# A change to a kernel

A Trainium2 kernel in raw Bass. Each change is traced through the code before it is run; then its result is given, and at the end why.

## The inputs

The reference program's inputs, by name, type and shape:

~~~text
x: float32 [32, 112, 256]
ctx_768: float32 [32, 375, 192]
L0_xattn_Wq: float32 [256, 1024]
L0_xattn_Wkv: float32 [192, 2048]
L0_xattn_Wproj: float32 [1024, 256]
L0_xattn_bproj: float32 [256]
L0_ffn_gate_w: float32 [256, 8]
L0_ffn_gate_up_w: float32 [8, 256, 1024]
L0_ffn_down_w: float32 [8, 512, 256]
~~~

## The kernel

This version passes the check below. Parts that the changes do not touch are left out, as marked.

~~~python
from contextlib import ExitStack
import numpy as np
import concourse.bass as bass
from concourse import mybir
from concourse.alu_op_type import AluOpType as ALU
F32 = mybir.dt.float32
F32R = mybir.dt.float32r
BF16 = mybir.dt.bfloat16
I32 = mybir.dt.int32
U32 = mybir.dt.uint32
ACT = mybir.ActivationFunctionType
AX = mybir.AxisListType
B, LQ, C = 32, 112, 256
LKV, CTX = 375, 192
H, DK = 16, 64
HD = H * DK
P = 128
NP = B // 2
KT, KR = 3, LKV // 3
LKE = LKV + 1
NJ = HD // P
HB = H // 2
CT = CTX - P
EPS = 1e-5
SCALE = DK ** -0.5
E, FF = 8, 512
TOK = B * LQ
CAP = TOK // P * P
# ... lines 29 to 34 stand in the diff
    out = []
    if step == 0 and odd:
        out += [("xT", 0), ("xT", 1)]
    if step % 2 == 1:
        out.append(("K", step // 2))
        if odd:
            out.append(("q", step // 2))
    if step in (2, 4, 6):
        out.append(("V", (1, step // 2 - 1)))
    if step in (10, 12, 14):
        out.append(("V", (0, step // 2 - 5)))
    if step == 8:
        out += [("yT", 0), ("yT", 1)]
    return [(odd, step, kind, a) for kind, a in out]
# ... lines 49 to 55 left out
class Ahead:
    def __init__(self, i):
        self.items = START if i is None else LAST if isinstance(i, int) and i == NP - 1 else PAIR
        k = 0 if i is None else i
        base = 0 if i is None else 1
        self.first = i is None
# ... lines 62 to 65 left out
    def at(self, odd, step):
# ... lines 67 to 83 left out
def known(v):
    return isinstance(v, int)
def there(v, end):
    return not known(v) or 0 <= v < end
def over_pairs(eng, body, first=1, end=NP - 1, tail=True):
    for i in range(first):
        body(i)
    with eng.Fori(first, end) as i:
        body(i)
    for i in range(end, NP):
# ... lines 94 to 107 stand in the diff
    return t[b] if known(b) else t[bass.ds(b, 1)].rearrange("o q c -> (o q) c")
def attention_and_experts(nc, x, ctx_in, Wq, Wkv, Wproj, bproj, gate_w, gate_up_w, down_w, out):
    x2_dram = nc.dram_tensor("x2_scratch", [B, LQ, C], F32).ap()
    bins = nc.dram_tensor("bins", [E * STRIDE + IDLE * P, C], F32).ap()
    y_dram = nc.dram_tensor("expert_rows", [NT * P, C], F32).ap()
    with ExitStack() as stack:
        base = (nc.sbuf_base + 63) // 64 * 64
        size = (nc.sbuf_usable_end - base) // 64 * 64 - 64
        stack.enter_context(nc.sbuf_tensor("arena", [P, size // 4], F32))
        place = {"at": base + 64}
        def sb(name, shape, dt):
            bytes_ = int(np.prod(shape[1:])) * (2 if dt == BF16 else 4)
            t = nc.alloc_sbuf_tensor_at(name, shape, dt, offset=place["at"])
            place["at"] += (bytes_ + 31) // 32 * 32
            assert place["at"] <= base + size, name
# ... lines 123 to 129 stand in the diff
        iota_e = sb("iota_e", [P, E], F32)
        le_mask = sb("le_mask", [P, E, E], F32)
        iota_tile = sb("iota_tile", [P, CAP // P], F32)
        iota_t = sb("iota_t", [P, NT], F32)
        iota_p = sb("iota_p", [P, E], F32)
        zero = sb("zero", [P, C], F32)
        running = sb("running", [P, E], F32)
        choice = sb("choice", [LQ, B, 2], F32)
        rank = sb("rank", [LQ, B, 2], F32)
# ... lines 139 to 147 stand in the diff
        WkvH = sb("WkvH", [P, 2 * HD], F32R)
        WkvL = sb("WkvL", [P, 2 * HD], F32R)
        WkvT = sb("WkvT", [P, 2 * HD], F32R)
        WkvU = sb("WkvU", [CT, 2 * HD], F32R)
        WpH = sb("WpH", [P, NJ, C], F32R)
        WpL = sb("WpL", [P, NJ, C], F32R)
        gw = sb("gw", [P, 2, E], F32)
        bias = sb("bias", [LQ, C], F32)
# ... lines 156 to 182 left out
        hn = sb("hn", [LQ, 2, C], F32)
# ... lines 184 to 195 left out
        bin_at = sb("bin_at", [LQ, E], F32)
        picked = sb("picked", [LQ, 2, E], F32)
        rank2 = sb("rank2", [LQ, 2], F32)
# ... lines 199 to 214 stand in the diff
        t_ee = sb("t_ee", [P, E, E], F32)
        cum = sb("cum", [P, E], F32)
        cum_ex = sb("cum_ex", [P, E], F32)
        t_te = sb("t_te", [P, NT, E], F32)
        t_tc = sb("t_tc", [P, NT, E], F32)
        e_of = sb("e_of", [P, NT], F32)
        prev = sb("prev", [P, NT], F32)
        within = sb("within", [P, NT], F32)
# ... lines 223 to 233 stand in the diff
        down_ps = banks[6:8]
        raw_in = [sem(f"raw_in{k}") for k in range(2)]
        small_in = sem("small_in")
        consts = sem("consts")
        passed = sem("passed")
        w_hi, w_lo = sem("w_hi"), sem("w_lo")
# ... lines 240 to 251 left out
        proj_made, x2_done, x2_out = sem("proj_made"), sem("x2_done"), [sem("x2_out0"), sem("x2_out1")]
# ... lines 253 to 256 left out
        logits_made, top_neg, gates_done = sem("logits_made"), sem("top_neg"), sem("gates_done")
        top_done, topi_done, topf_done = sem("top_done"), sem("topi_done"), sem("topf_done")
        onehot_done, chosen_done = sem("onehot_done"), sem("chosen_done")
        counts_made, binat_done, running_done = sem("counts_made"), sem("binat_done"), sem("running_done")
        picked_done, rank_done, row_done = sem("picked_done"), sem("rank_done"), sem("row_done")
        tsum_done, tinv_done = sem("tsum_done"), sem("tinv_done")
        kept = sem("kept")
# ... lines 264 to 283 stand in the diff
        def _(sp):
            def load_y(b, slot):
                rows = ctx_in[b:b + 1] if known(b) else ctx_in[bass.ds(b, 1)]
                rows = rows.rearrange("o (k p) c -> p (o k) c", p=KR)
                sp.dma_start(y_sb[:, slot, :, 0:CTX], rows).then_inc(y_in[slot], 16)
                sp.dma_start(y_sb[:, slot, :, CTX:2 * P], rows[:, :, P:CTX]).then_inc(y_in[slot], 16)
            def load_x(pair):
                rows = x[bass.ds(2 * pair, 2)] if not known(pair) else x[2 * pair:2 * pair + 2]
                sp.dma_start(x_sb[:], rows.rearrange("b q c -> q b c")).then_inc(x_in, 16)
            sp.sem_inc(x2_out[1], 16)
            load_y(0, 0)
            sp.dma_start(raw[:, 0, :], Wkv[0:P, :]).then_inc(raw_in[0], 16)
            load_x(0)
            sp.dma_start(raw[0:CT, 1, :], Wkv[P:CTX, :]).then_inc(raw_in[1], 16)
            sp.dma_start(raw[CT:P, 1, :], Wkv[P:CTX, :]).then_inc(raw_in[1], 16)
            load_y(1, 1)
            sp.dma_start(gw[:], gate_w.rearrange("(k p) e -> p k e", p=P)).then_inc(small_in, 16)
            sp.dma_start(bias[:], bproj.rearrange("(o c) -> o c", o=1).to_broadcast([LQ, C])).then_inc(small_in, 16)
            sp.wait_ge(w_lo, 1)
            sp.dma_start(raw[:, 0, :], Wq.rearrange("(k p) n -> p k n", p=P)).then_inc(raw_in[0], 16)
            sp.wait_ge(w_lo, 2)
            sp.dma_start(raw[:, 1, :], Wproj.rearrange("(k p) n -> p k n", p=P)).then_inc(raw_in[1], 16)
# ... lines 306 to 312 left out
            sp.wait_ge(consts, 1)
            for k in range(IDLE):
                r = E * STRIDE + k * P
# ... lines 316 to 321 stand in the diff
                        if not known(b) or b >= 2:
                            sp.wait_ge(xb_done, b - 1)
                        sp.dma_start(x_res[:, odd, :], dram_at(x, b)).then_inc(xres_in[odd], 16)
                    if there(b - 1, B):
                        sp.wait_ge(x2_done, b)
                        sp.dma_start(dram_at(x2_dram, b - 1), x2[:, 1 - odd, :]).then_inc(x2_out[1 - odd], 16)
                    if not known(i) or i + 2 < NP:
                        sp.wait_ge(made, a.made(a.find(odd, "yT", 1)))
                        load_y(b + 4, odd)
                    if odd and (not known(i) or i + 2 < NP):
                        sp.wait_ge(xn_done, 2 * (i + 2))
                        load_x(i + 2)
            over_pairs(sp, pair, 1, NP - 2)
            sp.wait_ge(plan, N_PLAN)
            sp.wait_ge(counts_made, B)
            sp.wait_ge(gates_done, B)
            sp.wait_ge(x2_out[0], 16 * NP)
# ... lines 339 to 385 stand in the diff
            pool.memset(ident[:], 0.0).then_inc(consts, 1)
            pool.memset(before[:], 1.0).then_inc(consts, 1)
            pool.memset(ones[:], 1.0).then_inc(consts, 1)
# ... lines 389 to 394 stand in the diff
                      allow_small_or_imprecise_dtypes=True).then_inc(consts, 1)
            pool.iota(iota_tile[:], [[P, CAP // P]], base=0, channel_multiplier=0,
                      allow_small_or_imprecise_dtypes=True).then_inc(consts, 1)
            pool.iota(iota_t[:], [[1, NT]], base=0, channel_multiplier=0,
                      allow_small_or_imprecise_dtypes=True).then_inc(consts, 1)
            pool.iota(iota_p[:], [[STRIDE, E]], base=0, channel_multiplier=1,
                      allow_small_or_imprecise_dtypes=True).then_inc(consts, 1)
            pool.wait_ge(consts, N_CONSTS - 3)
            pool.affine_select(out=ident[:], in_=ident[:], compare_op=ALU.not_equal, fill=1.0, base=0,
                               pattern=[[-1, P]], channel_multiplier=1).then_inc(consts, 1)
            pool.affine_select(out=before[:], in_=before[:], compare_op=ALU.is_gt, fill=0.0, base=0,
                               pattern=[[1, LQ]], channel_multiplier=-1).then_inc(consts, 1)
            pool.affine_select(out=le_mask[:], in_=le_mask[:], compare_op=ALU.is_ge, fill=0.0, base=0,
                               pattern=[[1, E], [-1, E]], channel_multiplier=0).then_inc(consts, 1)
            def norm_x(pair):
# ... lines 410 to 419 left out
                for r in range(2):
                    pool.tensor_scalar(xn[:, r, :], x_sb[:, r, :], mv1[:, r, 0:1], std1[:, r, 1:2],
                                       ALU.subtract, ALU.mult).then_inc(xn_done, 1)
            norm_x(0)
            def scatter(b, slot):
                pool.wait_ge(row_done, b + 1)
                pool.sem_inc(passed, 1)
# ... lines 427 to 432 stand in the diff
                    if there(b, B):
                        pool.wait_ge(xres_in[odd], 16 * (i + 1))
                        if known(b) and b == 0:
# ... lines 436 to 441 left out
                    if there(b - 1, B):
# ... lines 443 to 447 left out
                        if not known(b) or b >= 3:
                            pool.wait_ge(scattered[1 - odd], 32 * (i - 1 + odd))
                        pool.wait_ge(rs2, b)
                        pool.sem_inc(passed, 1)
                        pool.tensor_scalar(hn[:, 1 - odd, :], x2[:, 1 - odd, :], mv2[:, 0:1], std2[:, 1:2],
# ... lines 453 to 491 stand in the diff
                act.wait_ge(raw_in[slot], 16 * loads)
                nc.scalar.mul(dst, raw[:, slot, :], scale).then_inc(w_hi, 1)
            def evacuate(a, k):
                odd, step, kind, arg = a.items[k]
                src = A_ps[a.bank(k)]
                act.wait_ge(made, a.made(k))
                if kind == "V":
                    half, t = arg
                    nc.scalar.copy(V[:, t, half * 512:half * 512 + 512], src[0:KR, :]).then_inc(v_done, 1)
                elif kind == "K":
                    nc.scalar.copy(K_h[:, arg, :], src[:, 0:LKE]).then_inc(hi_done, 1)
                elif kind == "q":
                    nc.scalar.copy(q_h[:, arg, :], src[:, 0:2 * LQ]).then_inc(hi_done, 1)
                elif kind == "yT":
                    slot = 0 if step < 0 else odd
                    dst = (yA_h if arg == 0 else yB)[:, slot, 0:LKV]
                    nc.scalar.copy(dst, src[:, 0:LKV]).then_inc(hi_done, 1)
                else:
                    nc.scalar.copy(xT_h[:, :, arg * LQ:arg * LQ + LQ],
                                   src[:, 0:2 * LQ].rearrange("p (k q) -> p k q", k=2)).then_inc(hi_done, 1)
# ... lines 512 to 522 left out
            def pair(i):
                a = Ahead(i) if there(i, NP) else None
                for odd in (0, 1):
                    b = 2 * i + odd
                    for s in range(H):
# ... lines 528 to 537 left out
                        if s % 2 == 1 and there(g - 1, B * H):
# ... lines 539 to 541 left out
                            nc.scalar.copy(probT[:, 0, :], PT_ps[0][0:KR, 0:KT * LQ]).then_inc(probT_even, 1)
                        if s in (3, 11) and there(b - (s == 3), B):
                            half = s == 3
                            n = 2 * (b - half) + half
                            act.wait_ge(OT_made, n + 1)
                            nc.scalar.copy(OT_h[:, 4 * half:4 * half + 4, :].rearrange("p j q -> p (j q)"),
                                           C_ps[:, 0:4 * LQ]).then_inc(OT_hi, 1)
                        if s == 13 and there(b - 1, B):
                            act.wait_ge(top_neg, b)
                            nc.scalar.activation(gates[:], C_ps[0:LQ, 0:E], ACT.Exp,
# ... lines 552 to 575 stand in the diff
                dve.wait_ge(x_in, 16 * (pair + 1))
                if not known(pair) or pair > 0:
                    dve.wait_ge(xn_done, 2 * pair)
# ... lines 579 to 584 left out
            def low_part(a, k):
                odd, step, kind, arg = a.items[k]
                if kind == "V":
                    return
                src = A_ps[a.bank(k)]
# ... lines 590 to 594 left out
                elif kind == "yT":
                    slot = 0 if step < 0 else odd
# ... lines 597 to 603 left out
                nc.vector.tensor_tensor(lo, ps, hi.bitcast(F32), ALU.subtract).then_inc(lo_done, 1)
# ... lines 605 to 609 left out
            nc.vector.tensor_tensor(WkvL[:], raw[:, 0, :], WkvH[:].bitcast(F32), ALU.subtract).then_inc(w_lo, 1)
            dve.wait_ge(w_hi, 2)
            nc.vector.tensor_tensor(WkvU[:], raw[0:CT, 1, :], WkvT[0:CT, :].bitcast(F32), ALU.subtract).then_inc(w_lo, 1)
# ... lines 613 to 615 left out
            nc.vector.scalar_tensor_tensor(WqL[:].rearrange("p k n -> p (k n)"), raw[:, 0, :], SCALE,
                                           WqH[:].rearrange("p k n -> p (k n)").bitcast(F32),
                                           ALU.mult, ALU.subtract).then_inc(w_lo, 1)
# ... lines 619 to 621 left out
            nc.vector.tensor_tensor(WpL[:].rearrange("p k n -> p (k n)"), raw[:, 1, :],
                                    WpH[:].rearrange("p k n -> p (k n)").bitcast(F32), ALU.subtract).then_inc(w_lo, 1)
            def normalise(n, k):
# ... lines 625 to 628 left out
                nc.vector.tensor_tensor(O_sb[:, k * 512:k * 512 + 512].rearrange("p (h d) -> p h d", h=HB),
                                        O_ps[0:LQ, :].rearrange("p (h d) -> p h d", h=HB),
                                        inv_sum[:].unsqueeze(2).to_broadcast([LQ, HB, DK]),
                                        ALU.mult).then_inc(O_done, 1)
            def residual(i, b, slot):
                dve.wait_ge(proj_made, b + 1)
                dve.wait_ge(xb_done, b + 1)
                if not known(b) or b >= 2:
                    dve.wait_ge(x2_out[slot], 16 * i)
                nc.vector.tensor_tensor(x2[:, slot, :], C_ps[0:LQ, 0:C], x_bias[:, slot, :], ALU.add).then_inc(x2_done, 1)
                dve.wait_ge(x2_done, b + 1)
                nc.vector.bn_stats(stat2[:], x2[:, slot, :]).then_inc(st2, 1)
# ... lines 641 to 643 left out
            def choose(b):
                dve.wait_ge(gates_done, b + 1)
# ... lines 646 to 664 left out
            def assign(b, slot):
# ... lines 666 to 669 left out
                nc.vector.tensor_tensor(picked[:], onehot[:], bin_at[:].unsqueeze(1).to_broadcast([LQ, 2, E]),
                                        ALU.mult).then_inc(picked_done, 1)
# ... lines 672 to 674 left out
                nc.vector.scalar_tensor_tensor(bin_row[:, slot, :], top_f[:], float(STRIDE), rank2[:],
                                               ALU.mult, ALU.add).then_inc(row_done, 1)
                nc.vector.tensor_copy(row_at(rank, b), rank2[:]).then_inc(kept, 1)
                nc.vector.tensor_copy(row_at(choice, b), top_f[:]).then_inc(kept, 1)
            def pair(i):
                a = Ahead(i) if there(i, NP) else None
                for odd in (0, 1):
                    b = 2 * i + odd
                    for s in range(H):
# ... lines 684 to 699 left out
                        if s in (3, 11) and there(b - (s == 3), B):
                            half = int(s == 3)
                            dve.wait_ge(OT_hi, 2 * (b - half) + half + 1)
                            nc.vector.tensor_tensor(OT_l[:, 4 * half:4 * half + 4, :].rearrange("p j q -> p (j q)"),
                                                    C_ps[:, 0:4 * LQ],
                                                    OT_h[:, 4 * half:4 * half + 4, :].rearrange("p j q -> p (j q)").bitcast(F32),
                                                    ALU.subtract).then_inc(OT_lo, 1)
# ... lines 707 to 726 left out
            def step(ins):
                done[0] += 1
                ins.then_inc(plan, 1)
                dve.wait_ge(plan, done[0])
            dve.wait_ge(running_done, B)
            dve.wait_ge(kept, 3 * B)
            step(nc.vector.tensor_tensor(pad_row[:], iota_p[:], running[:], ALU.add))
            step(nc.vector.tensor_tensor(t_cmp[:], running[:].unsqueeze(2).to_broadcast([P, E, CAP // P]),
                                         iota_tile[:].unsqueeze(1).to_broadcast([P, E, CAP // P]), ALU.is_gt))
            step(nc.vector.tensor_reduce(n_tiles[:], t_cmp[:], AX.X, ALU.add))
            step(nc.vector.tensor_tensor(t_ee[:], n_tiles[:].unsqueeze(1).to_broadcast([P, E, E]), le_mask[:], ALU.mult))
            step(nc.vector.tensor_reduce(cum[:], t_ee[:], AX.X, ALU.add))
            step(nc.vector.tensor_tensor(cum_ex[:], cum[:], n_tiles[:], ALU.subtract))
            step(nc.vector.tensor_tensor(t_te[:], cum[:].unsqueeze(1).to_broadcast([P, NT, E]),
                                         iota_t[:].unsqueeze(2).to_broadcast([P, NT, E]), ALU.is_le))
            step(nc.vector.tensor_reduce(e_of[:], t_te[:], AX.X, ALU.add))
            step(nc.vector.tensor_tensor(t_tc[:], t_te[:], cum[:].unsqueeze(1).to_broadcast([P, NT, E]), ALU.mult))
            step(nc.vector.tensor_reduce(prev[:], t_tc[:], AX.X, ALU.max))
# ... lines 745 to 751 stand in the diff
            step(nc.vector.tensor_tensor(t_bc[:], t_be[:], cum_ex[0:LQ, :].unsqueeze(1).to_broadcast([LQ, 2 * B, E]), ALU.mult))
            step(nc.vector.tensor_reduce(first_tile[:], t_bc[:], AX.X, ALU.add))
# ... lines 754 to 778 stand in the diff
                    nc.vector.scalar_tensor_tensor(g_sum[:, s, :], g_rows[:, s, 0, :], w[:, 0:1], g_x[:, s, :],
                                                   ALU.mult, ALU.add).then_inc(gsum_done, 1)
                    dve.wait_ge(gsum_done, b + 1)
                    if not known(i) or i > 0:
# ... lines 783 to 791 stand in the diff
            def split_product(dst, pairs):
                todo = [(w, m) for wh, wl, mh, ml in pairs for w, m in ((wh, mh), (wh, ml), (wl, mh))]
                for n, (w, m) in enumerate(todo):
                    last = mm(dst, w, m, start=n == 0, stop=n == len(todo) - 1)
                return last
            def make(a, k, pair):
                odd, step, kind, arg = a.items[k]
                dst = A_ps[a.bank(k)]
                if not a.first or k >= 2:
# ... lines 801 to 807 left out
                slot = 1 - odd
                if kind == "yT":
                    slot = 0 if step < 0 else odd
                    pe.wait_ge(y_in[slot], 32 * (1 if a.first else pair + 2))
                    for t in range(KT):
                        last = nc.tensor.transpose(dst[:, t * KR:t * KR + KR], y_sb[:, slot, t, arg * P:arg * P + P],
                                                   ident[0:KR, 0:KR])
                elif kind == "xT":
                    pe.wait_ge(xn_done, 2 * (0 if a.first else pair + 1) + arg + 1)
                    for t in range(2):
                        last = nc.tensor.transpose(dst[:, t * LQ:t * LQ + LQ], xn[:, arg, t * P:t * P + P],
                                                   ident[0:LQ, 0:LQ])
                elif kind == "K":
# ... lines 821 to 823 left out
                    last = product_ctx(dst[:, 0:LKE], c, slot, slice(0, LKE), True)
                elif kind == "q":
                    if arg == 0:
                        pe.wait_ge(lo_done, a.split(a.find(1, "xT", 1)))
                        if a.first:
                            pe.wait_ge(w_lo, 3)
                    c = slice(arg * P, arg * P + P)
                    last = split_product(dst[:, 0:2 * LQ], [(WqH[:, t, c], WqL[:, t, c], xT_h[:, t, :], xT_l[:, t, :])
                                                            for t in range(2)])
                else:
                    half, t = arg
                    if half:
                        slot = odd
                    c = slice(HD + half * 512, HD + half * 512 + 512)
                    last = product_ctx(dst[0:KR, :], c, slot, slice(t * KR, t * KR + KR), False)
                last.then_inc(made, 1)
            def product_ctx(dst, c, slot, rows, weights_stay):
# ... lines 841 to 843 left out
                for n, (w, y) in enumerate(todo):
                    last = mm(dst, w if weights_stay else y, y if weights_stay else w,
# ... lines 846 to 853 left out
            pe.wait_ge(consts, N_CONSTS)
            a = Ahead(None)
            for k in range(len(a.items)):
                if k == 4:
                    pe.wait_ge(w_lo, 2)
                make(a, k, None)
            def scores(a, i, odd, s, g):
# ... lines 861 to 868 left out
                rows = slice(r * DK, r * DK + DK)
# ... lines 870 to 872 left out
            def turn_prob(i, odd, s, g):
# ... lines 874 to 877 left out
                for t in range(KT):
                    last = nc.tensor.transpose(PT_ps[k][0:KR, t * LQ:t * LQ + LQ],
                                               prob[:, k, t * KR:t * KR + KR], ident[0:LQ, 0:LQ])
                last.then_inc(probT_made, 1)
            def weigh(a, i, odd, s, g):
# ... lines 883 to 893 left out
                for t in range(KT):
                    last = mm(O_ps[0:LQ, head % HB * DK:head % HB * DK + DK], probT[:, k, t * LQ:t * LQ + LQ],
                              V[:, t, head * DK:head * DK + DK], start=t == 0, stop=t == KT - 1)
                last.then_inc(pv_made, 1)
            def turn_O(half):
                for j in range(4):
                    last = nc.tensor.transpose(C_ps[:, j * LQ:j * LQ + LQ],
                                               O_sb[:, (4 * half + j) * P:(4 * half + j) * P + P], ident[0:LQ, 0:LQ])
                last.then_inc(OT_made, 1)
            def after_attention(b, s, odd):
                if s == 1 and there(b - 2, B):
                    pe.wait_ge(chosen_done, b - 1)
                    pe.wait_ge(gates_done, b - 1)
                    mm(C_ps[0:LQ, 0:E], before[:], chosen[:], start=True, stop=True)
                    mm(C_ps[:, E:2 * E], ones[:], chosen[:], start=True, stop=True).then_inc(counts_made, 1)
# ... lines 909 to 913 left out
                if s == 5 and there(b - 1, B):
                    pe.wait_ge(OT_lo, 2 * b)
                    if known(b) and b == 1:
                        pe.wait_ge(w_lo, 4)
                    split_product(C_ps[0:LQ, 0:C], [(OT_h[:, j, :], OT_l[:, j, :], WpH[:, j, :], WpL[:, j, :])
                                                    for j in range(NJ)]).then_inc(proj_made, 1)
                if s == 8 and there(b - 1, B):
                    pe.wait_ge(x2_done, b)
                    pe.wait_ge(hn_done, b)
                    for t in range(2):
                        last = nc.tensor.transpose(C_ps[:, t * LQ:t * LQ + LQ], hn[:, 1 - odd, t * P:t * P + P],
                                                   ident[0:LQ, 0:LQ])
                    last.then_inc(hnT_made, 1)
# ... lines 927 to 931 left out
                if s == 13 and there(b - 1, B):
# ... lines 933 to 937 left out
                    for t in range(2):
                        last = mm(C_ps[0:LQ, 0:E], hnT[:, t, :], gw[:, t, :], start=t == 0, stop=t == 1)
                    last.then_inc(logits_made, 1)
            def pair(i):
                a = Ahead(i) if there(i, NP) else None
                for odd in (0, 1):
                    b = 2 * i + odd
                    for s in range(H):
# ... lines 946 to 948 left out
                        for k in (a.at(odd, s) if a else ()):
# ... lines 950 to 952 left out
                        after_attention(b, s, odd)
                        if there(g - 2, B * H):
                            weigh(a, i, odd, s, g - 2)
# ... lines 956 to 1008 stand in the diff
    from concourse import bacc
    from concourse.bass_utils import run_bass_kernel_spmd
    nc = bacc.Bacc("TRN2", target_bir_lowering=False, num_devices=1)
# ... lines 1012 to 1016 left out
    out = nc.dram_tensor("out", (B, LQ, C), F32, kind="ExternalOutput").ap()
# ... lines 1018 to 1020 left out
~~~

## The check

Each version is built for the chip and then run in the instruction-level simulator with its race detector on. The run must end, and the outputs must be finite and agree with the reference within bounds. A version can fail by a data race, a semaphore race, a deadlock, NaN or inf, wrong values, a read of memory that it has not written, or a refusal by the build. The simulator fills memory that was never written with NaN and refuses most reads of bytes that still belong to an earlier tile.

## Change 1, to the kernel above

~~~diff
--- before.py
+++ after.py
@@ -29,6 +29,7 @@
 assert CAP == TOK
 STRIDE = CAP + P
 NT = (2 * TOK + E * (P - 1)) // P
+assert NT % 4 == 3
 IDLE = NT - 2 * TOK // P
 FJ = FF // P
 def ahead(odd, step):
@@ -94,14 +95,11 @@
         body(i)
     if tail:
         body(NP)
-def over_tiles(eng, body):
-    for t in range(4):
-        body(t // 2, t, t % 2)
-    with eng.Fori(2, NT // 2) as i:
-        for k in range(2):
-            body(i, 2 * i + k, k)
-    body(NT // 2, NT - 1, 0)
-    body(NT // 2, NT, 1)
+def over_tiles(body_of, eng):
+    body_of(0)
+    with eng.Fori(1, NT // 4) as i:
+        body_of(i)
+    body_of(NT // 4)
 def row_at(t, b):
     return t[:, b, :] if known(b) else t[:, bass.ds(b, 1), :].rearrange("p o k -> p (o k)")
 def dram_at(t, b):
@@ -123,7 +121,6 @@
             return t
         def sem(name):
             return stack.enter_context(nc.semaphore(name))
-        raw = sb("raw", [P, 2, 2048], F32)
         ident = sb("ident", [P, P], F32)
         before = sb("before", [LQ, LQ], BF16)
         ones = sb("ones", [LQ, P], BF16)
@@ -139,9 +136,11 @@
         share = sb("share", [LQ, B, 2], F32)
         row_of = sb("row_of", [LQ, B, 2], I32)
         tile_row = sb("tile_row", [P, NT], I32)
-        tile_expert = sb("tile_expert", [P, NT], I32)
-        row_now = sb("row_now", [LQ, 2, 2], I32)
+        tile_expert = sb("tile_expert", [P, NT + 5], I32)
+        row_now = sb("row_now", [LQ, 4, 2], I32)
         pad_row = sb("pad_row", [P, E], I32)
+        wgu_at = place["at"]
+        raw = sb("raw", [P, 2, 2 * 2 * FF], F32)
         shared_from = place["at"]
         WqH = sb("WqH", [P, 2, HD], F32R)
         WqL = sb("WqL", [P, 2, HD], F32R)
@@ -199,16 +198,25 @@
         bin_row = sb("bin_row", [LQ, 2, 2], I32)
         top_sum = sb("top_sum", [LQ, 1], F32)
         inv_top = sb("inv_top", [LQ, 1], F32)
-        place["at"] = shared_from
-        Wd = sb("Wd", [P, E, FJ, C], F32)
+        part1_end = place["at"]
+        wd_at = base + size - E * FJ * C * 4
+        early = -(-(part1_end - wd_at) // (FJ * C * 4))
+        place["at"] = wgu_at
         Wgu = sb("Wgu", [P, E, 2, 2, 2 * FF], F32R)
-        h_in = sb("h_in", [P, 2, C], F32)
-        hT_h = sb("hT_h", [P, 2, P], F32R)
-        hT_l = sb("hT_l", [P, 2, P], F32R)
+        h_in = sb("h_in", [P, 4, C], F32)
+        hT_h = sb("hT_h", [P, 2, 2, P], F32R)
+        hT_l = sb("hT_l", [P, 2, 2, P], F32R)
         silu = sb("silu", [P, FF], F32)
         hid = sb("hid", [P, FF], F32)
         hidT = sb("hidT", [P, FJ, P], F32)
         y_out = sb("y_out", [P, 2, C], F32)
+        g_rows = sb("g_rows", [LQ, 4, 2, C], F32)
+        g_x = sb("g_x", [LQ, 4, C], F32)
+        g_sum = sb("g_sum", [LQ, 4, C], F32)
+        g_out = sb("g_out", [LQ, 4, C], F32)
+        assert place["at"] <= wd_at
+        place["at"] = wd_at
+        Wd = sb("Wd", [P, E, FJ, C], F32)
         place["at"] = shared_from
         t_cmp = sb("t_cmp", [P, E, CAP // P], F32)
         n_tiles = sb("n_tiles", [P, E], F32)
@@ -223,11 +231,6 @@
         t_be = sb("t_be", [LQ, 2 * B, E], F32)
         t_bc = sb("t_bc", [LQ, 2 * B, E], F32)
         first_tile = sb("first_tile", [LQ, 2 * B], F32)
-        place["at"] = shared_from
-        g_rows = sb("g_rows", [LQ, 2, 2, C], F32)
-        g_x = sb("g_x", [LQ, 2, C], F32)
-        g_sum = sb("g_sum", [LQ, 2, C], F32)
-        g_out = sb("g_out", [LQ, 2, C], F32)
         banks = [stack.enter_context(nc.psum_tensor(f"bank{k}", [P, 512], F32)) for k in range(8)]
         S_ps, PT_ps, A_ps, O_ps, C_ps = banks[0:2], banks[2:4], banks[4:6], banks[6], banks[7]
         gate_ps, up_ps, hT_ps, hidT_ps = banks[0:2], banks[2:4], banks[4], banks[5]
@@ -264,20 +267,20 @@
         scattered = [sem("scattered0"), sem("scattered1")]
         idle_out, pads_out = sem("idle_out"), sem("pads_out")
         plan = sem("plan")
-        wd_in = sem("wd_in")
-        wgu_raw = [sem("wgu_raw0"), sem("wgu_raw1")]
+        wd_early, wd_in = sem("wd_early"), sem("wd_in")
+        wgu_raw = [sem(f"wgu_raw{e}") for e in range(E)]
         wgu_hi, wgu_lo = sem("wgu_hi"), sem("wgu_lo")
-        h_in_ld = [sem("h_in0"), sem("h_in1")]
+        h_in_ld = [sem(f"h_in{k}") for k in range(4)]
         hT_made, hT_hi, hT_lo = sem("hT_made"), sem("hT_hi"), sem("hT_lo")
         gate_made, up_made, silu_done, hid_done = sem("gate_made"), sem("up_made"), sem("silu_done"), sem("hid_done")
         hidT_made, hidT_done, down_made, y_done = sem("hidT_made"), sem("hidT_done"), sem("down_made"), sem("y_done")
         y_store = [sem("y_store0"), sem("y_store1")]
-        g_in = [sem("g_in0"), sem("g_in1")]
-        gx_in = [sem("gx_in0"), sem("gx_in1")]
+        g_in = [sem(f"g_in{k}") for k in range(4)]
+        gx_in = [sem(f"gx_in{k}") for k in range(4)]
         row_ready = sem("row_ready")
         gsum_done, gout_done = sem("gsum_done"), sem("gout_done")
-        out_store = [sem("out_store0"), sem("out_store1")]
-        N_CONSTS = 17
+        out_store = [sem(f"out_store{k}") for k in range(4)]
+        N_CONSTS = 18
         N_PLAN = 18
         block = stack.enter_context(nc.Block())
         @block.sync
@@ -316,6 +319,12 @@
                 sp.dma_start(bins[r:r + P, :], zero[:]).then_inc(idle_out, 16)
             def pair(i):
                 a = Ahead(i)
+                if known(i) and i == NP - 2:
+                    sp.wait_ge(w_lo, 4)
+                    sp.dma_start(raw[:, 1, :].rearrange("p (k n) -> p k n", k=2),
+                                 gate_up_w[0].rearrange("(k p) n -> p k n", p=P)).then_inc(wgu_raw[0], 16)
+                    sp.dma_start(Wd[:, early:E].rearrange("p e k n -> p (e k) n"),
+                                 down_w[early:E].rearrange("e (k p) n -> p (e k) n", p=P)).then_inc(wd_early, 16)
                 for odd in (0, 1):
                     b = 2 * i + odd
                     if there(b, B):
@@ -339,47 +348,42 @@
             sp.wait_ge(x2_out[1], 16 * NP + 16)
             sp.wait_ge(scattered[0], 32 * NP)
             sp.wait_ge(scattered[1], 32 * NP)
-            for e in range(E):
-                if e >= 2:
-                    sp.wait_ge(wgu_lo, e - 1)
-                sp.dma_start(raw[:, e % 2, :].rearrange("p (k n) -> p k n", k=2),
-                             gate_up_w[e].rearrange("(k p) n -> p k n", p=P)).then_inc(wgu_raw[e % 2], 16)
-                sp.dma_start(Wd[:, e], down_w[e].rearrange("(k p) n -> p k n", p=P)).then_inc(wd_in, 16)
-                if e == 0:
-                    sp.wait_ge(pads_out, 16 * E)
-                    sp.wait_ge(idle_out, 16 * IDLE)
+            sp.wait_ge(pads_out, 16 * E)
+            sp.wait_ge(idle_out, 16 * IDLE)
             def load_rows(t, slot):
                 r = sp.value_load(tile_row[0:1, t:t + 1] if known(t) else tile_row[0:1, bass.ds(t, 1)],
                                   min_val=0, max_val=E * STRIDE + (IDLE - 1) * P)
                 sp.dma_start(h_in[:, slot, :], bins[bass.ds(r, P), :]).then_inc(h_in_ld[slot], 16)
-            load_rows(0, 0)
-            def tile(i, t, k):
-                if there(t + 1, NT):
-                    if not known(t) or t >= 1:
-                        sp.wait_ge(hT_made, t)
-                    load_rows(t + 1, 1 - k)
-                if there(t - 1, NT):
-                    sp.wait_ge(y_done, t)
-                    rows = y_dram[(t - 1) * P:t * P, :] if known(t) else y_dram[bass.ds(t * P - P, P), :]
-                    sp.dma_start(rows, y_out[:, 1 - k, :]).then_inc(y_store[1 - k], 16)
-            over_tiles(sp, tile)
-            for k in range(2):
-                sp.wait_ge(y_store[k], 16 * ((NT + 1 - k) // 2))
-            def last_pair(i):
-                for k in range(2):
-                    b = 2 * i + k
-                    if not known(i) or i > 0:
-                        sp.wait_ge(gsum_done, b - 1)
-                    sp.dma_start(g_x[:, k, :], dram_at(x2_dram, b)).then_inc(gx_in[k], 16)
-                for k in range(2):
-                    b = 2 * i + k
+            def load_x2(b, slot):
+                sp.dma_start(g_x[:, slot, :], dram_at(x2_dram, b)).then_inc(gx_in[slot], 16)
+            for t in range(3):
+                load_rows(t, t)
+            for b in range(4):
+                load_x2(b, b)
+            def four_tiles(i):
+                for k in range(4):
+                    t = 4 * i + k
+                    if there(t + 3, NT):
+                        if not known(t) or t >= 1:
+                            sp.wait_ge(hT_made, t)
+                        load_rows(t + 3, (k + 3) % 4)
+                    if there(t - 1, NT):
+                        sp.wait_ge(y_done, t)
+                        rows = y_dram[(t - 1) * P:t * P, :] if known(t) else y_dram[bass.ds(t * P - P, P), :]
+                        sp.dma_start(rows, y_out[:, (k + 1) % 2, :]).then_inc(y_store[(k + 1) % 2], 16)
+            over_tiles(four_tiles, sp)
+            def last_four(i):
+                for k in range(4):
+                    b = 4 * i + k
                     sp.wait_ge(gout_done, b + 1)
                     sp.dma_start(dram_at(out, b), g_out[:, k, :]).then_inc(out_store[k], 16)
-            last_pair(0)
-            with sp.Fori(1, NP) as i:
-                last_pair(i)
-            for k in range(2):
-                sp.wait_ge(out_store[k], 16 * NP)
+                    if not known(i) or i < B // 4 - 1:
+                        load_x2(b + 4, k)
+            with sp.Fori(0, B // 4 - 1) as i:
+                last_four(i)
+            last_four(B // 4 - 1)
+            for k in range(4):
+                sp.wait_ge(out_store[k], 16 * (B // 4))
         @block.gpsimd
         def _(pool):
             pool.memset(zero[:], 0.0).then_inc(consts, 1)
@@ -389,6 +393,7 @@
             pool.memset(le_mask[:], 1.0).then_inc(consts, 1)
             pool.memset(minus_half[:], -0.5).then_inc(consts, 1)
             pool.memset(running[:], 0.0).then_inc(consts, 1)
+            pool.memset(tile_expert[:], 0).then_inc(consts, 1)
             for t in (yA_h, yA_l, yB):
                 pool.memset(t[:, :, LKV:LKE].bitcast(F32), 0.0).then_inc(consts, 1)
             pool.iota(iota_e[:], [[1, E]], base=0, channel_multiplier=0,
@@ -427,6 +432,12 @@
                 for k in range(2):
                     pool.indirect_dma_start(bins, bass.IndirectOffsetOnAxis(ap=bin_row[:, slot, k:k + 1], axis=0),
                                             hn[:, slot, :], None).then_inc(scattered[slot], 16)
+            def split_expert(e):
+                pool.wait_ge(wgu_raw[e], 16)
+                pool.tensor_copy(Wgu[:, e, 0], Wgu[:, e, 1].bitcast(F32)).then_inc(wgu_hi, 1)
+                pool.wait_ge(wgu_hi, e + 1)
+                pool.tensor_tensor(Wgu[:, e, 1], Wgu[:, e, 1].bitcast(F32), Wgu[:, e, 0].bitcast(F32),
+                                   ALU.subtract).then_inc(wgu_lo, 1)
             def pair(i):
                 for odd in (0, 1):
                     b = 2 * i + odd
@@ -453,39 +464,32 @@
                                            ALU.subtract, ALU.mult).then_inc(hn_done, 1)
                     if not odd and (not known(i) or i + 1 < NP):
                         norm_x(i + 1)
+                    if known(i) and i == NP - 1 and not odd:
+                        split_expert(0)
             over_pairs(pool, pair, 2)
             pool.wait_ge(plan, 1)
             for e in range(E):
                 pool.indirect_dma_start(bins, bass.IndirectOffsetOnAxis(ap=pad_row[:, e:e + 1], axis=0),
                                         zero[:], None).then_inc(pads_out, 16)
-            pool.wait_ge(plan, N_PLAN)
-            pool.wait_ge(counts_made, B)
-            pool.wait_ge(gates_done, B)
-            for k in range(2):
-                pool.wait_ge(scattered[k], 32 * NP)
-            for e in range(E):
-                pool.wait_ge(wgu_raw[e % 2], 16 * (e // 2 + 1))
-                src = raw[:, e % 2, :].rearrange("p (k n) -> p k n", k=2)
-                pool.tensor_copy(Wgu[:, e, 0], src).then_inc(wgu_hi, 1)
-                pool.wait_ge(wgu_hi, e + 1)
-                pool.tensor_tensor(Wgu[:, e, 1], src, Wgu[:, e, 0].bitcast(F32), ALU.subtract).then_inc(wgu_lo, 1)
+            for e in range(1, E):
+                split_expert(e)
             for k in range(2):
                 pool.wait_ge(y_store[k], 16 * ((NT + 1 - k) // 2))
-            def last_pair(i):
-                for s in range(2):
-                    b = 2 * i + s
+            def last_four(i):
+                for s in range(4):
+                    b = 4 * i + s
                     if not known(i) or i > 0:
                         pool.wait_ge(g_in[s], 32 * i)
-                        pool.wait_ge(gout_done, b - 1)
+                        pool.wait_ge(gout_done, b - 3)
                     pool.tensor_copy(row_now[:, s, :], row_at(row_of, b)).then_inc(row_ready, 1)
                     pool.wait_ge(row_ready, b + 1)
                     pool.sem_inc(passed, 1)
                     for k in range(2):
                         pool.indirect_dma_start(g_rows[:, s, k, :], None, y_dram,
                                                 bass.IndirectOffsetOnAxis(ap=row_now[:, s, k:k + 1], axis=0)).then_inc(g_in[s], 16)
-            last_pair(0)
-            with pool.Fori(1, NP) as i:
-                last_pair(i)
+            last_four(0)
+            with pool.Fori(1, B // 4) as i:
+                last_four(i)
         @block.scalar
         def _(act):
             def hi_of_weight(dst, slot, loads, scale=1.0):
@@ -552,24 +556,36 @@
                                                  bias=neg_top[:, 0:1]).then_inc(gates_done, 1)
             over_pairs(act, pair)
             act.wait_ge(plan, N_PLAN)
-            def hi_of_rows(t):
+            act.wait_ge(counts_made, B)
+            act.wait_ge(x2_out[0], 16 * NP)
+            act.wait_ge(x2_out[1], 16 * NP + 16)
+            act.wait_ge(scattered[0], 32 * NP)
+            act.wait_ge(scattered[1], 32 * NP)
+            act.dma_start(Wd[:, 0:early].rearrange("p e k n -> p (e k) n"),
+                          down_w[0:early].rearrange("e (k p) n -> p (e k) n", p=P)).then_inc(wd_in, 16)
+            for e in range(1, E):
+                act.dma_start(Wgu[:, e, 1].bitcast(F32),
+                              gate_up_w[e].rearrange("(k p) n -> p k n", p=P)).then_inc(wgu_raw[e], 16)
+            def hi_of_rows(t, slot):
                 act.wait_ge(hT_made, t + 1)
-                nc.scalar.copy(hT_h[:].rearrange("p k n -> p (k n)"), hT_ps[:, 0:2 * P]).then_inc(hT_hi, 1)
-            hi_of_rows(0)
-            def tile(i, t, k):
-                if there(t, NT):
-                    act.wait_ge(gate_made, t + 1)
-                    if not known(t) or t >= 1:
-                        act.wait_ge(hid_done, t)
-                    nc.scalar.activation(silu[:], gate_ps[k][:], ACT.Silu).then_inc(silu_done, 1)
-                if there(t + 1, NT):
-                    hi_of_rows(t + 1)
-                if there(t - 1, NT):
-                    act.wait_ge(down_made, t)
-                    if not known(t) or t >= 3:
-                        act.wait_ge(y_store[1 - k], 16 * (i - 1 + k))
-                    nc.scalar.copy(y_out[:, 1 - k, :], down_ps[1 - k][:, 0:C]).then_inc(y_done, 1)
-            over_tiles(act, tile)
+                nc.scalar.copy(hT_h[:, slot].rearrange("p k n -> p (k n)"), hT_ps[:, 0:2 * P]).then_inc(hT_hi, 1)
+            hi_of_rows(0, 0)
+            def four_tiles(i):
+                for k in range(4):
+                    t = 4 * i + k
+                    if there(t, NT):
+                        act.wait_ge(gate_made, t + 1)
+                        if not known(t) or t >= 1:
+                            act.wait_ge(hid_done, t)
+                        nc.scalar.activation(silu[:], gate_ps[k % 2][:], ACT.Silu).then_inc(silu_done, 1)
+                    if there(t + 1, NT):
+                        hi_of_rows(t + 1, (k + 1) % 2)
+                    if there(t - 1, NT):
+                        act.wait_ge(down_made, t)
+                        if not known(t) or t >= 3:
+                            act.wait_ge(y_store[(k + 1) % 2], 16 * (2 * i + (k - 1) // 2))
+                        nc.scalar.copy(y_out[:, (k + 1) % 2, :], down_ps[(k + 1) % 2][:, 0:C]).then_inc(y_done, 1)
+            over_tiles(four_tiles, act)
         @block.vector
         def _(dve):
             def norm_x(pair):
@@ -745,7 +761,7 @@
             step(nc.vector.tensor_tensor(within[:], iota_t[:], prev[:], ALU.subtract))
             step(nc.vector.tensor_scalar(within[:], within[:], float(P), None, ALU.mult))
             step(nc.vector.scalar_tensor_tensor(tile_row[:], e_of[:], float(STRIDE), within[:], ALU.mult, ALU.add))
-            step(nc.vector.tensor_scalar(tile_expert[:], e_of[:], float(E - 1), None, ALU.min))
+            step(nc.vector.tensor_scalar(tile_expert[:, 1:NT + 1], e_of[:], float(E - 1), None, ALU.min))
             choices = choice[:].rearrange("p b k -> p (b k)")
             step(nc.vector.tensor_tensor(t_be[:], choices.unsqueeze(2).to_broadcast([LQ, 2 * B, E]),
                                          iota_e[0:LQ, :].unsqueeze(1).to_broadcast([LQ, 2 * B, E]), ALU.is_equal))
@@ -754,25 +770,28 @@
             step(nc.vector.scalar_tensor_tensor(row_of[:].rearrange("p b k -> p (b k)"), first_tile[:], float(P),
                                                 rank[:].rearrange("p b k -> p (b k)"), ALU.mult, ALU.add))
             assert done[0] == N_PLAN
-            def lo_of_rows(t):
+            def lo_of_rows(t, slot):
                 dve.wait_ge(hT_hi, t + 1)
-                nc.vector.tensor_tensor(hT_l[:].rearrange("p k n -> p (k n)"), hT_ps[:, 0:2 * P],
-                                        hT_h[:].rearrange("p k n -> p (k n)").bitcast(F32), ALU.subtract).then_inc(hT_lo, 1)
-            lo_of_rows(0)
-            def tile(i, t, k):
-                if there(t - 1, NT):
-                    dve.wait_ge(hidT_made, t)
-                    nc.vector.tensor_copy(hidT[:].rearrange("p j n -> p (j n)"), hidT_ps[:]).then_inc(hidT_done, 1)
-                if there(t, NT):
-                    dve.wait_ge(silu_done, t + 1)
-                    dve.wait_ge(up_made, t + 1)
-                    nc.vector.tensor_tensor(hid[:], up_ps[k][:], silu[:], ALU.mult).then_inc(hid_done, 1)
-                if there(t + 1, NT):
-                    lo_of_rows(t + 1)
-            over_tiles(dve, tile)
-            def last_pair(i):
-                for s in range(2):
-                    b = 2 * i + s
+                nc.vector.tensor_tensor(hT_l[:, slot].rearrange("p k n -> p (k n)"), hT_ps[:, 0:2 * P],
+                                        hT_h[:, slot].rearrange("p k n -> p (k n)").bitcast(F32),
+                                        ALU.subtract).then_inc(hT_lo, 1)
+            lo_of_rows(0, 0)
+            def four_tiles(i):
+                for k in range(4):
+                    t = 4 * i + k
+                    if there(t - 1, NT):
+                        dve.wait_ge(hidT_made, t)
+                        nc.vector.tensor_copy(hidT[:].rearrange("p j n -> p (j n)"), hidT_ps[:]).then_inc(hidT_done, 1)
+                    if there(t + 1, NT):
+                        lo_of_rows(t + 1, (k + 1) % 2)
+                    if there(t, NT):
+                        dve.wait_ge(silu_done, t + 1)
+                        dve.wait_ge(up_made, t + 1)
+                        nc.vector.tensor_tensor(hid[:], up_ps[k % 2][:], silu[:], ALU.mult).then_inc(hid_done, 1)
+            over_tiles(four_tiles, dve)
+            def last_four(i):
+                for s in range(4):
+                    b = 4 * i + s
                     dve.wait_ge(gx_in[s], 16 * (i + 1))
                     dve.wait_ge(g_in[s], 32 * (i + 1))
                     w = row_at(share, b)
@@ -783,9 +802,9 @@
                         dve.wait_ge(out_store[s], 16 * i)
                     nc.vector.scalar_tensor_tensor(g_out[:, s, :], g_rows[:, s, 1, :], w[:, 1:2], g_sum[:, s, :],
                                                    ALU.mult, ALU.add).then_inc(gout_done, 1)
-            last_pair(0)
-            with dve.Fori(1, NP) as i:
-                last_pair(i)
+            last_four(0)
+            with dve.Fori(1, B // 4) as i:
+                last_four(i)
         @block.tensor
         def _(pe):
             mm = nc.tensor.matmul
@@ -956,53 +975,57 @@
             over_pairs(pe, pair)
             pe.wait_ge(plan, N_PLAN)
             pe.wait_ge(running_done, B)
-            def turn_rows(i, t, k):
-                pe.wait_ge(h_in_ld[k], 16 * (i + 1))
-                if not known(t) or t >= 1:
-                    pe.wait_ge(hT_lo, t)
+            def turn_rows(i, t, slot):
+                pe.wait_ge(h_in_ld[slot], 16 * (i + 1))
                 for j in range(2):
-                    last = nc.tensor.transpose(hT_ps[:, j * P:j * P + P], h_in[:, k, j * P:j * P + P], ident[:])
+                    last = nc.tensor.transpose(hT_ps[:, j * P:j * P + P], h_in[:, slot, j * P:j * P + P], ident[:])
                 last.then_inc(hT_made, 1)
-            def expert_of(t):
-                return pe.value_load(tile_expert[0:1, t:t + 1] if known(t) else tile_expert[0:1, bass.ds(t, 1)],
-                                     min_val=0, max_val=E - 1)
-            def hidden(dst, e, half):
+            def experts_from(i, first, n):
+                c = 4 * i + first + 1
+                return nc.values_load_multi_w_load_instructions(
+                    tile_expert[0:1, c:c + n] if known(i) else tile_expert[0:1, bass.ds(c, n)],
+                    engines=(mybir.EngineType.PE,), min_val=0, max_val=E - 1)[1]
+            def hidden(dst, e, slot, half):
                 c = slice(half * FF, half * FF + FF)
-                return split_product(dst, [(hT_h[:, j, :], hT_l[:, j, :], Wgu[:, e, 0, j, c], Wgu[:, e, 1, j, c])
+                return split_product(dst, [(hT_h[:, slot, j, :], hT_l[:, slot, j, :], Wgu[:, e, 0, j, c], Wgu[:, e, 1, j, c])
                                            for j in range(2)])
             turn_rows(0, 0, 0)
-            def tile(i, t, k):
-                if there(t, NT):
-                    e = expert_of(t)
-                    pe.wait_ge(hT_lo, t + 1)
-                    pe.wait_ge(wgu_lo, e + 1)
-                    if not known(t) or t >= 2:
-                        pe.wait_ge(silu_done, t - 1)
-                    hidden(gate_ps[k][:], e, 0).then_inc(gate_made, 1)
-                if there(t - 1, NT):
-                    pe.wait_ge(hid_done, t)
-                    if not known(t) or t >= 2:
-                        pe.wait_ge(hidT_done, t - 1)
-                    for j in range(FJ):
-                        last = nc.tensor.transpose(hidT_ps[:, j * P:j * P + P], hid[:, j * P:j * P + P], ident[:])
-                    last.then_inc(hidT_made, 1)
-                if there(t, NT):
-                    if not known(t) or t >= 2:
-                        pe.wait_ge(hid_done, t - 1)
-                    hidden(up_ps[k][:], e, 1).then_inc(up_made, 1)
-                if there(t + 1, NT):
-                    turn_rows(i + k, t + 1, 1 - k)
-                if there(t - 1, NT):
-                    e = expert_of(t - 1)
-                    pe.wait_ge(hidT_done, t)
-                    if known(t) and t == 1:
-                        pe.wait_ge(wd_in, 16 * E)
-                    if not known(t) or t >= 3:
-                        pe.wait_ge(y_done, t - 2)
-                    for j in range(FJ):
-                        last = mm(down_ps[1 - k][:, 0:C], hidT[:, j, :], Wd[:, e, j, :], start=j == 0, stop=j == FJ - 1)
-                    last.then_inc(down_made, 1)
-            over_tiles(pe, tile)
+            def four_tiles(i):
+                experts = experts_from(i, -1, 4) + experts_from(i, 3, 1)
+                for k in range(4):
+                    t = 4 * i + k
+                    if there(t, NT):
+                        e = experts[k + 1]
+                        pe.wait_ge(hT_lo, t + 1)
+                        pe.wait_ge(wgu_lo, e + 1)
+                        if not known(t) or t >= 2:
+                            pe.wait_ge(silu_done, t - 1)
+                        hidden(gate_ps[k % 2][:], e, k % 2, 0).then_inc(gate_made, 1)
+                    if there(t - 1, NT):
+                        pe.wait_ge(hid_done, t)
+                        if not known(t) or t >= 2:
+                            pe.wait_ge(hidT_done, t - 1)
+                        for j in range(FJ):
+                            last = nc.tensor.transpose(hidT_ps[:, j * P:j * P + P], hid[:, j * P:j * P + P], ident[:])
+                        last.then_inc(hidT_made, 1)
+                    if there(t + 1, NT):
+                        turn_rows(i if k < 3 else i + 1, t + 1, (k + 1) % 4)
+                    if there(t, NT):
+                        if not known(t) or t >= 2:
+                            pe.wait_ge(hid_done, t - 1)
+                        hidden(up_ps[k % 2][:], e, k % 2, 1).then_inc(up_made, 1)
+                    if there(t - 1, NT):
+                        pe.wait_ge(hidT_done, t)
+                        if known(t) and t == 1:
+                            pe.wait_ge(wd_early, 16)
+                            pe.wait_ge(wd_in, 16)
+                        if not known(t) or t >= 3:
+                            pe.wait_ge(y_done, t - 2)
+                        for j in range(FJ):
+                            last = mm(down_ps[(k + 1) % 2][:, 0:C], hidT[:, j, :], Wd[:, experts[k], j, :],
+                                      start=j == 0, stop=j == FJ - 1)
+                        last.then_inc(down_made, 1)
+            over_tiles(four_tiles, pe)
 _INS = ["x", "ctx_768", "L0_xattn_Wq", "L0_xattn_Wkv", "L0_xattn_Wproj", "L0_xattn_bproj",
         "L0_ffn_gate_w", "L0_ffn_gate_up_w", "L0_ffn_down_w"]
 def kernel(**inputs):
~~~

### Trace

**Step 1. The hunks in order.**
- An assert on `NT % 4`. `over_tiles` now runs groups of four: 0, `Fori(1, NT // 4)`, `NT // 4`.
- `raw` moves below `pad_row`, with `wgu_at` at its start. `tile_expert` gets NT+5 columns and `row_now` four slots.
- `Wgu` lies on `raw` and beyond. `h_in` and the `g_*` buffers have four slots, `hT_h`/`hT_l` two. `Wd` sits at the arena's end, split at `early`.
- Semaphores: 8 `wgu_raw`, 4 each of `h_in_ld`, `g_in`, `gx_in`, `out_store`, plus `wd_early`. `N_CONSTS` is 18.
- SP: early loads in pair NP-2, three row tiles ahead, `g_x` preloaded, `last_four`.
- Pool: a memset of `tile_expert`, `split_expert`, `last_four`.
- ACT: new waits, DMAs for `Wd` and for `Wgu` experts 1 to 7, slots in `hi_of_rows`.
- DVE: shifted `tile_expert`, `lo_of_rows` before `hid`, `last_four`.
- PE: `turn_rows` loses its wait, experts load in groups, `turn_rows` precedes the up product.

**Step 2. Trip counts.** TOK is 3584, so NT = (7168 + 1016) // 128 = 63 and 63 % 4 = 3. Groups are 0, 1 to 14, and 15. In the loop t runs 4 to 59, so `there(t + 3, NT)` being true for a symbolic t is right: the largest t+3 is 62. Group 15 has t = 60 to 63. At t = 63 only the `t - 1` work runs. Every tile is handled once.

**Step 3. Constants.** Memsets: the seven old ones, `tile_expert`, and three in the `yA_h, yA_l, yB` loop give 11. Four iotas give 15, which is N_CONSTS - 3. Three `affine_select` give 18. The `tile_expert` memset precedes the DVE write through Pool's own wait on 15, then `norm_x`, whose results feed the scores and, through them, the plan.

**Step 4. Expert columns.** DVE writes columns 1 to 63, column t+1 for tile t. `experts_from(i, -1, 4)` reads columns 4i to 4i+3 and `experts_from(i, 3, 1)` column 4i+4. So `experts[k + 1]` is tile 4i+k and `experts[k]` the one before. At i = 0 column 0 is a memset zero and unused; at i = 15 column 64 is also a memset zero, inside 68. The new loader's return shape is not printed; the code uses element `[1]` as a list.

**Step 5. Is Wgu expert 0 loaded over live bytes?** Each expert holds 16 KiB, two halves of 8 KiB. `Wgu[:, 0, 0]` is `raw[:, 0, :]` and `Wgu[:, 0, 1]` is `raw[:, 1, :]`, into which SP loads `gate_up_w[0]`. SP first does `sp.wait_ge(w_lo, 4)`, after `WpL`, the last printed reader of `raw`. SP's end is NP-2, so pair 14 is a known integer and the branch is emitted. Pool waits `wgu_raw[0]` before overwriting the first half, whose last reader `WqL` was w_lo 3. The second half is read under `Wgu` after being written at the same address through `raw`; the bytes are initialised. `t_cmp` and its kin start at `shared_from`, behind `raw`, so they miss expert 0.

**Step 6. Experts 1 to 7.** These cover part 1 and the plan scratch. ACT waits `plan` N_PLAN, `counts_made` B, both `x2_out`, both `scattered`, then issues DMAs. It lacks `gates_done`, but the plan follows `kept` 3B and `running_done`, behind `choose`, which waits for the last gates. PE's last part-1 product is the one counted by `counts_made`. Pool dropped those waits, yet `split_expert(e)` waits `wgu_raw[e]`, incremented only by ACT's DMA behind them. In-place subtraction has identical in and out patterns, and `wgu_hi` orders it after the copy. The DMA writes a bitcast F32 view; Pool's subtract rewrites those bytes as F32R before PE's `wgu_lo` wait.

**Step 7. Wd early.** Each expert takes 4096 bytes. The ceiling division puts expert `early` at or beyond `part1_end`, so the SP load touches no part-1 byte, provided early lies in 1 to 7. The left-out allocations decide that. PE waits both `wd_early` and `wd_in` at t = 1.

**Step 8. Space.** Phase two: Wgu 131072, h_in 4096, six 2048-byte buffers 12288, g_rows 8192, three g buffers 12288, sum 167936. Wd adds 32768, giving 200704. Printed persistent buffers add about 4.4 KB, near 205.1 KB against about 213 KB (208 KiB usable per the Trainium skill's SBUF page). The base offset is unseen, but over 7 KB remains.

**Step 9. The removed `hT_lo` wait.** What protects `hT_ps`, bank 4, when `turn_rows(t + 1)` writes it? In the same trip PE already did `pe.wait_ge(hT_lo, t + 1)` before the gate product, so DVE's read of tile t is over, and ACT's too by `hT_hi`.

**Step 10. Do two hT slots suffice now that turning precedes the up product?** ACT writes tile t+1 into the slot of t-1 after `hT_made` t+2. That increment sits on transposes behind up(t-1) in PE order, and the Trainium skill's TensorE page says matmuls complete in program order. At t = 5, tile 6 goes into slot 0 while up(5) reads slot 1. DVE's `hT_l` follows by `hT_hi`.

**Step 11. Deadlock from the DVE swap?** DVE at t: hidT(t-1), lo(t+1), hid(t). Lo needs ACT's hi(t+1), which follows silu(t) (gate(t), hid(t-1)) and turn(t+1). Turn needs hid(t-1) done and the row load issued at SP trip t-2, and stands behind gate(t) in PE order. No cycle. `hid` is rewritten only after `hidT_made` t.

**Step 12. Row and output slots.** Load t+3 uses slot (t-1)%4 after `hT_made` t. At t = 4 slot 3 reloads once tile 3 is turned; PE later waits `h_in_ld[3]` at 32 for tile 7, matching. ACT's y_store count for t = 4: slot 1, 16·(2-1) = 16, the store of tile 1. For t = 62, k = 2: slot 1, 16·30, tiles 1 to 59. Down banks: t-1 waits `y_done` t-2, the copy of t-3. Up and gate banks alternate with matching waits.

**Step 13. Final loop.** Pool for b = 4 waits `gout_done` 1 and `g_in[0]` 32. SP reloads `g_x[k]` after `gout_done` b+1, which follows the sum. DVE waits `out_store[s]` at 16i. Eight stores per slot end at 128. `y_dram` gathers start after Pool's 512 and 496. SP's dropped y_store waits guarded only the later phase: its `out` stores depend on Pool's gathers, and its `g_x` loads now go to bytes that no longer lie on `Wd`.

**Step 14. Weighing.** No printed line yields a fault. Riskiest is the load of `gate_up_w[0]` and Pool's write over `raw` during attention, closed by `sp.wait_ge(w_lo, 4)`. Remaining doubts are the value of `early`, the multi-value loader and the DMA through a bitcast F32R view. The forecast is a pass.

Verdict before the run: it passes the check (chance of passing: 79 in 100).

### Result

The version read memory that it had not written, or went out of bounds.

~~~text
RuntimeError: Attempt to read data for sbuf tensor Wgu_124 (id: 82) accessed memory that's potentially conflicting with
  - raw_67 (line 118, 
~~~

## Trying a fix

The message reports a read through `Wgu_124` of bytes that potentially conflict with `raw_67`; "line 118" belongs to `raw_67`, and the text is cut there. The change places `Wgu` at `wgu_at`, where `raw` starts. Its halves take 8192 bytes each, so `Wgu[:, 0, 1]` covers exactly `raw[:, 1, :]`. SP loads `gate_up_w[0]` there under the name `raw`, and after `wgu_raw[0]` the `tensor_copy` of `split_expert(0)` reads it as `Wgu`. The bytes are initialised, as step 5 says, but they still belong to `raw`. The repair must make the last write before that read one through `Wgu`. Retargeting the DMA does so at the same address, behind the same `w_lo` wait. Experts 1 to 7 are already loaded through `Wgu`, and no other printed load has this slip.

~~~diff
--- before.py
+++ after.py
@@ -322,5 +322,5 @@
                 if known(i) and i == NP - 2:
                     sp.wait_ge(w_lo, 4)
-                    sp.dma_start(raw[:, 1, :].rearrange("p (k n) -> p k n", k=2),
+                    sp.dma_start(Wgu[:, 0, 1].bitcast(F32),
                                  gate_up_w[0].rearrange("(k p) n -> p k n", p=P)).then_inc(wgu_raw[0], 16)
                     sp.dma_start(Wd[:, early:E].rearrange("p e k n -> p (e k) n"),
~~~

The DMA now writes all 8192 bytes of `Wgu[:, 0, 1]` as `Wgu`, so Pool's copy reads bytes of its own tensor; the other half is written by that copy before it is read. The destination has the shape and the bitcast of ACT's loads for experts 1 to 7. Space, counts and waits do not move. The remaining risk is a later fault that the stop in pair 15 hid, such as one in the expert loop or the final gathers. Chance of passing: 86 in 100.

The patched version passed the check.

The pass confirms that the refused read is gone and that nothing further fails in the check; the patched version was not run on a chip. The patch only quiets the check: the same bytes land at the same addresses in the same order. It gives up nothing of the change. "The repair must" is too strong, since Pool could read expert 0 through `raw`, untried. "The stop in pair 15" is likely only, as the message names no instruction.

## Why change 1 failed

The rule comes from the check's text: most reads of bytes that still belong to an earlier tile are refused, whatever their values, and this `tensor_copy` is one of them. Before the change, `src` in Pool's loop was itself a view of `raw`, so load and read named one tensor. By the code a chip would read the same landed bytes either way, the load's full 16 counts being waited for (not run on a chip).

The trace in hindsight. Step 5 went wrong. It had the whole overlap, then closed it with "The second half is read under `Wgu` after being written at the same address through `raw`; the bytes are initialised." That took initialisation at an address as enough, without testing the stated refusal of bytes belonging to an earlier tile.

The printed code showed the fault before the run: `raw` and `Wgu` are two `sb` allocations from `wgu_at`, and ACT's loads, `range(1, E)`, name `Wgu`, which made expert 0 the exception.

Step 14 repeats the error: `sp.wait_ge(w_lo, 4)` orders the load behind the old readers of `raw`, but does not change which tensor the new bytes belong to. "No printed line yields a fault" was therefore false. The tile counts of step 2 and the expert columns of step 4 hold.

To carry over. When a change lays a new SBUF tensor over an old one, check for each region that the last write before each read goes through the tensor that is read; a matching address and a correct semaphore do not satisfy this checker.
